# A change to a kernel

A Trainium2 kernel in Tile. Each change is traced through the code before it is run; then its result is given, and at the end why.

## The inputs

From the reference program:

~~~python
kernel_name = 'mk_macaron_d1_jaxref_r8_1a96ea'
~~~

The reference program's inputs, by name, type and shape:

~~~text
L0_attn_x: float32 [2, 1024, 128]
L0_attn_W_dkv: float32 [128, 32]
L0_attn_W_uk: float32 [32, 512]
L0_attn_W_uv: float32 [32, 512]
L0_attn_W_dq: float32 [128, 64]
L0_attn_W_uq: float32 [64, 512]
L0_attn_W_qr: float32 [64, 256]
L0_attn_W_kr: float32 [128, 32]
L0_attn_W_out: float32 [512, 128]
L0_attn_idx_wq: float32 [128, 256]
L0_attn_idx_wk: float32 [128, 64]
L0_attn_idx_w: float32 [4]
L0_attn_raw_delta: float32 [16]
L0_ffn_w_qkv: float32 [128, 384]
L0_ffn_w_o: float32 [128, 128]
L0_ffn_g1: float32 [128]
L0_ffn_b1: float32 [128]
L0_ffn_wg: float32 [128, 8]
L0_ffn_w1: float32 [8, 128, 512]
L0_ffn_bb1: float32 [8, 512]
L0_ffn_w2: float32 [8, 512, 128]
L0_ffn_bb2: float32 [8, 128]
L0_ffn_g2: float32 [128]
L0_ffn_b2: float32 [128]
~~~

## The kernel

This version passes the check below. Parts that the changes do not touch are left out, as marked.

~~~python
import math
from contextlib import ExitStack
import numpy as np
import concourse.bass as bass
import concourse.tile as tile
from concourse import mybir
from concourse.bass import ds, ts
from concourse.masks import make_identity
from concourse._compat import with_exitstack
F32 = mybir.dt.float32
BF16 = mybir.dt.bfloat16
I32 = mybir.dt.int32
U32 = mybir.dt.uint32
AF = mybir.ActivationFunctionType
ALU = mybir.AluOpType
AX = mybir.AxisListType
P = 128
B, L, D = 2, 1024, 128
NT = L // P
FH, FD = 16, 8
E, FF = 8, 512
NBLK = 15
NG = 4
H = 8
LW, NR = 64, 32
WIN = 79
SEG = P + WIN
ROW = 64
NEG = -1.0e30
SCALE_F = 1.0 / math.sqrt(FD)
SCALE_A = 96.0 ** -0.5
_C = {}
def _consts():
    cols = []
    def put(name, a):
        a = np.asarray(a, np.float64).reshape(P, -1).astype(np.float32)
        _C[name] = (sum(c.shape[1] for c in cols), a.shape[1])
        cols.append(a)
    p = np.arange(P)
    put("diag", np.where(p[None, :] > p[:, None], NEG, 0.0))
    put("tri", p[:, None] < p[None, :])
    put("diagt", np.where(p[None, :] < p[:, None], NEG, 0.0))
    _C["first"] = (0, sum(c.shape[1] for c in cols))
    theta = 1.0 / 10000.0 ** (2.0 * np.arange(16) / 32.0)
    t = np.arange(NT)[None, :] * P + p[:, None]
    tl = t + np.maximum(t - 63, 0)
    ra = (64 + NR // 2 * (p // 32 % 2)[:, None] + np.arange(NR // 2)) * theta[p % 16][:, None]
    lo = (p % 32 < 16)[:, None]
    put("ra", np.stack([np.where(lo, np.cos(ra), -np.sin(ra)), np.where(lo, np.sin(ra), np.cos(ra))], 2))
    put("rb", np.stack([np.where(lo, -np.sin(ra), -np.cos(ra)), np.where(lo, np.cos(ra), -np.sin(ra))], 2))
    put("rm", (p % 16)[:, None] == np.arange(16)[None, :])
    for nm, pos in (("q", t), ("l", tl)):
        ang = pos[:, :, None] * theta
        put("c" + nm, np.cos(ang))
        put("s" + nm, np.sin(ang))
    a = p // H
    c = np.arange(WIN)
    selm = np.where((p[None, :] // NR) != (a % 4)[:, None], NEG, 0.0)
    locm = np.where((c[None, :] >= a[:, None]) & (c[None, :] <= a[:, None] + 63), 0.0, NEG)
    loc0 = np.where(np.broadcast_to(c[None, :] < LW, (P, WIN)), 0.0, NEG)
    put("mg", np.concatenate([selm, locm, selm, locm], 1))
    put("m0", np.concatenate([selm, loc0, selm, loc0], 1))
    _C["set"] = (0, sum(c.shape[1] for c in cols))
    put("t4", (p[:, None] % 4) == np.arange(4)[None, :])
    put("g4", (p[:, None] // 4) == np.arange(32)[None, :])
    put("io32", np.broadcast_to(np.arange(NR), (P, NR)))
    put("eid", p // 3)
    put("past", np.where(p[None, :] > p[:, None], -3.0e38, 0.0))
    put("io8", np.broadcast_to(np.arange(8), (P, 8)))
    put("io8k", np.broadcast_to(np.tile(np.arange(8) * 128.0, 8), (P, 64)))
    e = np.arange(8)
    put("tri8", np.broadcast_to((e[None, :] < e[:, None]).reshape(-1), (P, 64)))
    put("blk", np.broadcast_to(np.repeat(np.arange(NBLK), 8), (P, NBLK * 8)))
    s = np.arange(96)
    cand = s[None, :] <= p[:, None] - LW
    fut = s[None, :] > np.maximum(p, 63)[:, None]
    put("f0", np.where(cand, 0.0, np.where(fut, -3.0e38, -3.3e38)))
    return np.concatenate(cols, 1)
_CST = _consts()
NC, NSET, NFST = _CST.shape[1], _C["set"][1], _C["first"][1]
@with_exitstack
def kernel_body(ctx: ExitStack, tc: tile.TileContext, x, W_dkv, W_uk, W_uv, W_dq, W_uq, W_qr, W_kr,
                        W_out, idx_wq, idx_wk, idx_w, raw_delta, w_qkv, w_o, g1, b1, wg, w1, bb1, w2, bb2,
                        g2, b2, cst, out, dbg=None):
    nc = tc.nc
    V, S, G, T, SP = nc.vector, nc.scalar, nc.gpsimd, nc.tensor, nc.sync
    def bc(ap, shape, *dims):
        for d_ in dims:
            ap = ap.unsqueeze(d_)
        return ap.broadcast_to(shape)
    def after(inst, last):
        tc.add_manual_dep(inst.ins, last.ins.name,
                          mybir.DependencyInfo(mybir.DependencyClass.Sync, mybir.DependencyReason.DATA), reason="group")
    c1 = ctx.enter_context(tc.tile_pool(name="c1", bufs=1))
    pb = ctx.enter_context(tc.tile_pool(name="pb", bufs=2))
    fa = ctx.enter_context(tc.tile_pool(name="fa", bufs=2))
    dr = ctx.enter_context(tc.tile_pool(name="dr", bufs=2, space=bass.MemoryType.DRAM))
    d1 = ctx.enter_context(tc.tile_pool(name="d1", bufs=1, space=bass.MemoryType.DRAM))
    ps = ctx.enter_context(tc.tile_pool(name="ps", bufs=2, space=bass.MemoryType.PSUM))
    TAG = {}
    KTB, QTB, GTB = 1, 2, 5
    BUFS = {"s": 2, "w": 1, "e": 1, "av": 1, "d": 2, "i": 1}
    state, turns = {"mid": False}, {}
    def free(tag, alone):
        if state["mid"]:
            return tag
        turns[tag] = turns.get(tag, -1) + 1
        return alone[turns[tag] % len(alone)]
    FT = "d"
    WT, XT = "dw", "i"
    PT = "i"
    ET = "e"
    EXPLN = "natural_log_exp_and_others"
    def bank(tag, dt=F32, n=512):
        tag = TAG.get(tag, tag)
        return ps.tile([P, n], dt, tag=tag, name="ps_" + tag, bufs=BUFS[tag])
    GROUPS = [[(0, 2, 1), (2, 2, 1), (4, 2, 1), (6, 2, 1)], [(0, 4, 0), (4, 4, 0)], [(0, 4, 0), (4, 4, 0)],
              [(0, 4, 0), (4, 2, 1), (6, 2, 1)]]
    ALL = [(a, t0, nt, dn) for a in range(4) for t0, nt, dn in GROUPS[a]]
    X = [pb.tile([P, NT, D], F32, tag="X", name=f"X{b}") for b in range(B)]
    def load_x(b, t0, nt):
        SP.dma_start(X[b][:, t0:t0 + nt, :], x[b, P * t0:P * (t0 + nt)].rearrange("(i p) d -> p i d", p=P))
    load_x(0, 0, 2)
    wqkv = fa.tile([P, 2 * D], F32, tag="hh", name="wqkv", bufs=1)
    S.dma_start(wqkv, w_qkv[:, 0:2 * D])
    first = fa.tile([P, 512], F32, tag="hp", name="first", bufs=1)
    S.dma_start(first[:, 0:NFST], cst[:, 0:NFST])
    C = c1.tile([P, NC - NSET], F32, name="C")
    def cc(name):
        o, n = _C[name]
        return C[:, o - NSET:o - NSET + n]
    idf = c1.tile([P, P], F32, name="idf")
    make_identity(nc, idf)
    idb = c1.tile([P, P], BF16, name="idb")
    kst = c1.tile([P, FH // 2, L], BF16, name="kst")
    qz = [[c1.tile([P, 4 * 512], BF16, name=f"qz{j}{n}") for n in range(2)] for j in range(2)]
    def quad(j, k, nt):
        return qz[j][k // 2 % 2][:, 0:4 * P * nt].rearrange("p (u t) -> p u t", u=4)
    onesr = fa.tile([2, L], BF16, tag="oT", name="onesr", bufs=1)
    V.memset(onesr, 1.0)
    zt = fa.tile([P, D], F32, tag="xbT", name="zt")
    V.memset(zt, 0.0)
    for m in range(8):
        G.memset(kst[:, m, :], 0.0)
    for n in range(2):
        for j in range(2):
            (V if n == j == 0 else G).memset(qz[j][n], 0.0)
    S.preload_act_table_set(EXPLN)
    wqk = c1.tile([P, 2, D], F32, name="wqk")
    for k in range(2):
        V.tensor_copy(wqk[:, k, :].rearrange("p (j d m) -> p j d m", j=2, d=FD),
                      wqkv[:, ts(k, D)].rearrange("p (m j d) -> p j d m", j=2, d=FD))
    V.tensor_copy(idb, idf)
    zb = zt.bitcast(BF16)
    qD, kD = {}, {}
    def parts(t0, nt):
        if (t0, nt) not in qD:
            qD[t0, nt] = q_ = d1.tile([7, 2, FD, FH // 2, P * nt], BF16, name=f"qD{t0}{nt}")
            kD[t0, nt] = d1.tile([2, 48, FH // 2, P * nt], BF16, name=f"kD{t0}{nt}")
            SP.dma_start(q_[6].rearrange("j d m (a t) -> (j d m) a t", t=256), bc(zb[:, 0:256], [P, nt // 2, 256], 1))
        return qD[t0, nt], kD[t0, nt]
    diagb = c1.tile([P, P], BF16, name="diagb")
    trib = c1.tile([P, P], BF16, name="trib")
    diagt = c1.tile([P, P], BF16, name="diagt")
    oneb = c1.tile([P, P], BF16, name="oneb")
    wv = c1.tile([P, D], F32, name="wv")
    wo = c1.tile([P, D], F32, name="wo")
    wgs = c1.tile([P, E], F32, name="wgs")
    g1b, b1b, g2b, b2b = (c1.tile([P, D], F32, name=n) for n in ("g1b", "b1b", "g2b", "b2b"))
    iwb = c1.tile([P, 4], F32, name="iwb")
    eb1 = c1.tile([P, 4 * E], F32, name="eb1")
    eb2 = c1.tile([E, D], F32, name="eb2")
    VP = FH * 9
    Vt = [c1.tile([P, NT * VP + 23], F32, name=f"Vt{b}") for b in range(B)]
    xs = [[d1.tile([NBLK * P, D], F32, name=f"xs{b}{g}") for g in range(2)] for b in range(B)]
    ysl = [[d1.tile([NBLK * P, D], F32, name=f"ysl{b}{g}") for g in range(2)] for b in range(B)]
    def prepare_stream():
        for j in range(2):
            SP.dma_start(kst[64 * j + 48:64 * j + 50, :, :], bc(onesr, [2, FH // 2, L], 1))
        load_x(0, 2, 2)
        yield 2.5
        SP.dma_start(wv, w_qkv[:, 2 * D:3 * D])
        V.tensor_copy(diagb, first[:, 0:P])
# ... lines 184 to 198 left out
        ebt = fa.tile([4 * E, P], F32, tag="xbT", name="ebt")
# ... lines 200 to 210 left out
    mgb = c1.tile([P, 2 * SEG], BF16, name="mgb")
    m0b = c1.tile([P, 2 * SEG], BF16, name="m0b")
    WA = c1.tile([P, 288], F32, name="WA")
    WB = c1.tile([P, 288], F32, name="WB")
    iwq = c1.tile([P, 256], F32, name="iwq")
    iwk = c1.tile([P, 2, 64], F32, name="iwk")
    Wvo = c1.tile([P, 2, D], F32, name="Wvo")
    ebs = c1.tile([P, FF + D], BF16, name="ebs")
    tabs = {}
    RM = c1.tile([P, NR // 2, 2, 16], F32, name="RM")
    for nm, n in (("q", NT), ("l", NT)):
        tabs[nm] = (c1.tile([P, n, 16], F32, name="ct" + nm), c1.tile([P, n, 16], F32, name="st" + nm))
    def setup(su):
        bbt = su.tile([E, FF + D], F32, name="bbt")
        SP.dma_start(bbt[:, 0:FF], bb1)
        SP.dma_start(bbt[:, FF:FF + D], bb2)
        bsp = su.tile([E, 3, FF + D], BF16, name="bsp")
# ... lines 228 to 233 left out
        Cs = su.tile([P, NSET - NFST], F32, name="Cs")
        SP.dma_start(Cs, cst[:, NFST:NSET])
        def cs(name):
            o, n = _C[name]
            return Cs[:, o - NFST:o - NFST + n]
# ... lines 239 to 245 left out
        dlt = su.tile([P, 17], F32, name="dlt")
# ... lines 247 to 250 left out
        dl = su.tile([P, 17], F32, name="dl")
# ... lines 252 to 254 left out
        cd = su.tile([P, 17], F32, name="cd")
        sd = su.tile([P, 17], F32, name="sd")
        pih = su.tile([P, 1], F32, name="pih")
        V.memset(pih, math.pi)
        S.activation(sd, dl, AF.Sin, scale=-2.0 * math.pi, bias=pih)
        after(S.preload_act_table_set(EXPLN), S.activation(cd, dl, AF.Sin, scale=-math.pi))
# ... lines 261 to 263 left out
        va = su.tile([64, NR // 2, 2], F32, name="va")
        vb = su.tile([64, NR // 2, 2], F32, name="vb")
# ... lines 266 to 270 left out
        for nm, n in (("q", NT), ("l", NT)):
# ... lines 272 to 274 left out
            tm = su.tile([P, n, 16], F32, name="tm" + nm)
            tn = su.tile([P, n, 16], F32, name="tn" + nm)
# ... lines 277 to 282 left out
        wdq = su.tile([P, 64], F32, name="wdq")
        SP.dma_start(wdq, W_dq)
        wuq = su.tile([64, 512], F32, name="wuq")
        SP.dma_start(wuq, W_uq)
        wqr = su.tile([64, 512], F32, name="wqr")
        SP.dma_start(wqr[:, 0:256], W_qr)
        wuk = su.tile([32, 512], F32, name="wuk")
        SP.dma_start(wuk, W_uk)
        wuv = su.tile([32, 512], F32, name="wuv")
        SP.dma_start(wuv, W_uv)
        wou = su.tile([64, H, D], F32, name="wou")
# ... lines 294 to 296 left out
        wdqT = su.tile([64, P], F32, name="wdqT")
        S.copy(wdqT, pt[0:64, 0:P])
        uqT = su.tile([64, H, 64], F32, name="uqT")
        pt = bank("d")
        for h in range(H):
            T.transpose(pt[0:64, ts(h, 64)], wuq[:, ts(h, 64)], idf[0:64, 0:64])
        S.copy(uqT.rearrange("p h c -> p (h c)"), pt[0:64, :])
        ukT = su.tile([64, H, 32], F32, name="ukT")
        uvT = su.tile([64, H, 32], F32, name="uvT")
        pt = bank("d")
        for h in range(H):
            T.transpose(pt[0:64, ts(h, 32)], wuk[:, ts(h, 64)], idf[0:32, 0:32])
            T.transpose(pt[0:64, ts(8 + h, 32)], wuv[:, ts(h, 64)], idf[0:32, 0:32])
        S.copy(ukT.rearrange("p h c -> p (h c)"), pt[0:64, 0:256])
        S.copy(uvT.rearrange("p h c -> p (h c)"), pt[0:64, 256:512])
        pt = bank("d")
        for h in range(H):
            T.matmul(pt[0:64, ts(h, 32)], uqT[:, h, :], ukT[:, h, :], start=True, stop=True)
        S.copy(wqr[:, 256:512], pt[0:64, 0:256])
        pt = bank("d")
        T.matmul(pt, wdqT, wqr, start=True, stop=True)
        S.copy(WA[:, 0:256], pt[:, 0:256])
        S.copy(WB[:, 0:256], pt[:, 256:512])
        pt = bank("d")
        for h in range(H):
            T.matmul(pt[ts(h % 4, 32), ts(h // 4, P)], uvT[:, h, :], wou[:, h, :], start=True, stop=True)
        S.copy(Wvo.rearrange("p a d -> p (a d)"), pt[:, 0:256])
    def norm(pairs, key, pool=fa):
        n = len(pairs)
        bs = pool.tile([P, 4, 6], F32, tag="bs" + key, name="bs", bufs=1)
        mv = pool.tile([P, 4, 2], F32, tag="mv" + key, name="mv", bufs=1)
        for k, (_, src) in enumerate(pairs):
            V.bn_stats(bs[:, k, :], src)
            V.bn_aggr(mv[:, k, :], bs[:, k, :])
        vr = pool.tile([P, 4], F32, tag="vr" + key, name="vr", bufs=1)[:, 0:n]
        y = pool.tile([P, 4], F32, tag="rs" + key, name="rs", bufs=1)[:, 0:n]
        t_ = pool.tile([P, 4], F32, tag="rt" + key, name="rt", bufs=1)[:, 0:n]
        V.tensor_scalar(vr, mv[:, 0:n, 1], 1e-5, None, ALU.add)
        V.tensor_scalar(y.bitcast(I32), vr.bitcast(I32), -0.5, 1597463007.0, ALU.mult, ALU.add)
        for _ in range(3):
# ... lines 337 to 342 left out
    def turned(dst, src, tag, n=4):
        pt_ = bank(tag)
        for i in range(n):
            T.transpose(pt_[:, ts(i, P)], src(i), idf)
        S.copy(dst[:, 0:P * n], pt_[:, 0:P * n])
    events, clock, pace = {}, [0.0], {}
    def mark(*ev):
        events[ev] = clock[0]
# ... lines 351 to 364 left out
    class Attend:
        def __init__(self, a):
            self.a, self.b = a, a % 2
            self.h = pb.tile([P, NT, D], F32, tag="h", name=f"h{a}")
            self.on = {}
        def project(self, t0, nt):
            b, h, n = self.b, self.h, P * nt
            norm([(h[:, i, :], X[b][:, i, :]) for i in range(t0, t0 + nt)], "p")
            hT = fa.tile([P, 512], F32, tag="hT", name="hT", bufs=1)
# ... lines 374 to 376 left out
            for which in (1, 0):
                pp = bank(PT)
                T.matmul(pp[:, 0:n], wqk[:, which, :], hT[:, 0:n], start=True, stop=True)
                if which or nt > 2:
                    sp_ = fa.tile([P, 3, 512], BF16, tag="sp", name="sp", bufs=1)
                o = 0 if which or nt > 2 else n
                sp, rr = sp_[:, :, o:o + n], pp[:, 0:n]
                S.copy(sp[:, 0, :], pp[:, 0:n])
                V.tensor_tensor(rr, rr, sp[:, 0, :], ALU.subtract)
                V.tensor_copy(sp[:, 1, :], rr)
# ... lines 387 to 397 left out
            for i in range(nt):
                T.matmul(pv[:, ts(i, P)], hT[:, ts(i, P)], wv, start=True, stop=True)
            S.copy(Vt[b][:, t0 * VP:(t0 + nt) * VP].rearrange("p (i h c) -> p i h c", i=nt, c=9)[:, :, :, 0:FD],
                   pv[:, 0:n].rearrange("p (i h d) -> p i h d", i=nt, d=FD))
            yield 1.5
        def keys(self, t0, nt, m0):
            for j in range(2):
                SP.dma_start(kst[64 * j:64 * j + 48, m0:m0 + 4, P * t0:P * (t0 + nt)], kD[t0, nt][j, :, m0:m0 + 4, :])
        def maxima(self, t0, nt, n_, k_):
# ... lines 407 to 409 left out
            mx = fa.tile([P, 2, 4, 4], F32, tag="mx", name="mx")[:, :, :, 0:nt]
# ... lines 411 to 427 left out
        def settle(self, t0, nt, j, q, mx):
# ... lines 429 to 431 left out
            mm = fa.tile([P, 2, 16], BF16, tag="mm", name="mm")[:, :, 0:4 * nt]
# ... lines 433 to 438 left out
            ms = fa.tile([16, 2, P], BF16, tag="ms", name="ms")
# ... lines 440 to 443 left out
        def weigh(self, t0, nt, n_, k_, before):
            j_, m0, N = n_ % 2, 4 * (n_ // 2), P * nt
            q = quad(j_, k_, nt)
            if t0 not in self.on:
                self.on[t0] = fa.tile([P, 4, FH, FD], F32, tag="on", name="on", bufs=2)
# ... lines 449 to 451 left out
            def values(j, off, prs, last):
                for u in range(4):
                    hh = 2 * (m0 + u) + j_
                    m_ = T.matmul(av[32 * u:32 * u + 32, off:N], Vt[self.b][:, VP * j + 9 * hh:VP * j + 9 * hh + 32], prs[u],
                                  start=(j == 0), stop=(j == nk - 1))
                    if u == 0:
                        after(m_, last)
            pend, m = None, 0
            for j in range(nk):
# ... lines 461 to 464 left out
                for u0 in range(0, 4, per):
# ... lines 466 to 471 left out
                    pr = fa.tile([P, 512], F32, tag="pr", name="pr", bufs=PRB)
# ... lines 473 to 486 left out
            oT = fa.tile([P, 512], F32, tag="oT", name="oT", bufs=OTB)
            S.copy(oT[:, 0:N], av[:, 0:N])
            def rest():
                po = bank(free("w", WT))
                for il in range(nt):
                    T.transpose(po[:, ts(il, P)], oT[:, ts(il, P)], idf)
                pv = po[:, 0:N].rearrange("p (i h c) -> p i h c", h=4, c=32)
                rz = fa.tile([P, 4, 4, 1], F32, tag="rz", name="rz")[:, 0:nt]
                V.reciprocal(rz, pv[:, :, :, 8:9])
                h1 = 2 * m0 + j_
                V.tensor_tensor(on[:, :, h1:h1 + 7:2, :], pv[:, :, :, 0:8], rz.broadcast_to([P, nt, 4, FD]), ALU.mult)
            self.rest = rest
        def close(self, t0, nt):
            h4, on = self.h[:, t0:t0 + nt, :], self.on[t0]
            oTn = fa.tile([P, 512], F32, tag="oTn", name="oTn", bufs=1)
            turned(oTn, lambda il: on[:, il].rearrange("p h d -> p (h d)"), ET, nt)
            pw = bank(ET)
            for il in range(nt):
                T.matmul(pw[:, ts(il, P)], oTn[:, ts(il, P)], wo, start=True, stop=True)
            hp = fa.tile([P, 4, D], F32, tag="hp", name="hp", bufs=1)[:, 0:nt]
            V.tensor_tensor(hp, pw[:, 0:P * nt].rearrange("p (i d) -> p i d", d=D), h4, ALU.add)
            norm([(hp[:, il, :], hp[:, il, :]) for il in range(nt)], "c")
            V.tensor_tensor(hp, hp, bc(g1b, [P, nt, D], 1), ALU.mult)
            V.tensor_tensor(h4, hp, bc(b1b, [P, nt, D], 1), ALU.add)
    class Experts:
        def __init__(self, att, t0, nt):
            self.nt, self.h = nt, att.h[:, t0:t0 + nt, :]
            self.xs, self.ysl = xs[att.b][t0 // 4], ysl[att.b][t0 // 4]
        def gate(self):
            h, NG = self.h, self.nt
            self.hT = hT1 = fa.tile([P, 512], F32, tag="oTn", name="hT1", bufs=1)
# ... lines 518 to 521 left out
            lg = fa.tile([P, 4, E], F32, tag="lg", name="lg", bufs=1)[:, 0:NG]
            V.tensor_copy(lg.rearrange("p i e -> p (i e)"), pg[:, 0:NG * E])
            self.lt = lt = fa.tile([P, 4, 8], F32, tag="lt", name="lt", bufs=1)[:, 0:NG]
            ix = fa.tile([P, 4, 8], U32, tag="ix", name="ix", bufs=1)[:, 0:NG]
# ... lines 526 to 528 left out
            fx = fa.tile([P, 4, 2], F32, tag="fx", name="fx", bufs=1)[:, 0:NG]
            V.tensor_copy(fx, ix[:, :, 0:2])
            self.oh = oh = fa.tile([P, 2, 4, E], F32, tag="oh", name="oh", bufs=1)[:, :, 0:NG]
# ... lines 532 to 534 left out
            self.wt = wt = pb.tile([P, 4, 2], F32, tag="wt", name="wt")[:, 0:NG]
# ... lines 536 to 540 left out
        def route(self):
            h, oh = self.h, self.oh
            ab = fa.tile([P, NG + 1, E], BF16, tag="ab", name="ab", bufs=1)
            V.memset(ab[:, NG, :], 0.0)
            V.tensor_tensor(ab[:, 0:NG, :], oh[:, 0], oh[:, 1], ALU.add)
            NE = NG * E
# ... lines 547 to 551 left out
            cn = fa.tile([P, NE + E], F32, tag="cn", name="cn", bufs=1)
            V.tensor_copy(cn, pc[:, 0:NE + E])
            g8 = fa.tile([P, E, 8], F32, tag="g8", name="g8", bufs=1)
            nb = fa.tile([P, E], F32, tag="nb", name="nb", bufs=1)
            sb = fa.tile([P, E], F32, tag="sb", name="sb", bufs=1)
# ... lines 557 to 565 left out
            self.sl = sl = pb.tile([P, 2, NG], I32, tag="sl", name="sl")
            slf = fa.tile([P, 2, NG], F32, tag="slf", name="slf", bufs=1)
# ... lines 568 to 570 left out
            be = fa.tile([P, NBLK, E], F32, tag="be", name="be", bufs=1)
            self.bi = bi = pb.tile([P, NBLK], I32, tag="bi", name="bi")
            bf = fa.tile([P, NBLK], F32, tag="bf", name="bf", bufs=1)
# ... lines 574 to 577 left out
            self.be = bsel = pb.tile([P, NBLK], BF16, tag="bsel", name="bsel")
# ... lines 579 to 583 left out
        def load1(self, kb):
            ev = SP.value_load(self.bi[0:1, kb:kb + 1], min_val=0, max_val=E - 1)
            xb = fa.tile([P, D], F32, tag="xb", name="xb", bufs=2)
            SP.dma_start(xb, self.xs[ts(kb, P), :])
            ew1 = fa.tile([P, FF], F32, tag="ew1", name="ew1", bufs=2)
            SP.dma_start(ew1, w1[ds(ev, 1)].rearrange("e p f -> p (e f)"))
            return kb, ev, xb, ew1
        def load2(self, ev):
            ew2 = fa.tile([P, 4, D], F32, tag="ew2", name="ew2", bufs=2)
            SP.dma_start(ew2, w2[ds(ev, 1)].rearrange("e (c p) d -> p (e c) d", p=P))
            return ew2
        def blocks(self, groups):
            order = [kb for grp in groups for kb in grp]
            nxt = self.load1(order[0])
            for grp in groups:
                hbs, evs = [], []
                for kb in grp:
# ... lines 601 to 606 left out
                    xbT = fa.tile([P, P], F32, tag="xbT", name="xbT")
# ... lines 608 to 613 left out
                    hb = fa.tile([P, FF], F32, tag="hb", name="hb", bufs=HBB)
                    last = S.copy(hb, ph)
                    hbs.append(hb)
                    yield COST["ex1"]
# ... lines 618 to 623 left out
                for n, (kb, hb) in enumerate(zip(grp, hbs)):
# ... lines 625 to 632 left out
                    yb = fa.tile([P, D], F32, tag="yb", name="yb")
# ... lines 634 to 636 left out
        def dense(self, late):
# ... lines 638 to 641 left out
            def take():
                k_[0] += 1
                return bank(banks[k_[0] % len(banks)])
            gw = fa.tile([P, 2, E], F32, tag="gw", name="gw", bufs=1)[:, 0:nt]
            g2_ = fa.tile([P, 2, E], F32, tag="gv", name="gv", bufs=1)[:, 0:nt]
# ... lines 647 to 652 left out
            gT = fa.tile([E, 2 * P], F32, tag="hp", name="gT", bufs=1)
# ... lines 654 to 657 left out
            self.hh = hh = fa.tile([P, 2, D], F32, tag="hd", name="hd", bufs=1)[:, 0:nt]
            V.tensor_tensor(hh, pw[:, 0:n].rearrange("p (i d) -> p i d", d=D), h, ALU.add)
            md = mid[0].md if late else None
            def loads(e):
                if late:
                    ew = md.tile([P, 16, ROW], F32, tag="Gt", name="ew", bufs=GTB).rearrange("p a c -> p (a c)")
                    ew1, ew2 = ew[:, 0:FF], ew[:, FF:2 * FF].rearrange("p (c d) -> p c d", d=D)
                else:
                    ew1 = fa.tile([P, FF], F32, tag="ew1", name="ew1", bufs=2)
                    ew2 = fa.tile([P, 4, D], F32, tag="ew2", name="ew2", bufs=2)
                SP.dma_start(ew1, w1[e])
                SP.dma_start(ew2, w2[e].rearrange("(c p) d -> p c d", p=P))
                return ew1, ew2
            def hidden():
                if late:
                    hb = md.tile([P, 16, ROW], F32, tag="Gt", name="hid", bufs=GTB).rearrange("p a c -> p (a c)")
                    return hb[:, 0:2 * n], hb[:, 512:512 + 2 * n]
                return [fa.tile([P, FF], F32, tag="hb", name="hb", bufs=HBB)[:, 0:2 * n] for _ in range(2)]
# ... lines 676 to 710 left out
        def combine(self):
            h, wt, sl, NG = self.h, self.wt, self.sl, self.nt
            self.hh = hh = fa.tile([P, 4, D], F32, tag="hh", name="hh", bufs=1)
            for i in range(NG):
                yk = []
                for k in range(2):
                    y_ = fa.tile([P, D], F32, tag=f"yk{k}", name="yk", bufs=1)
                    G.indirect_dma_start(out=y_, out_offset=None, in_=self.ysl,
                                         in_offset=bass.IndirectOffsetOnAxis(ap=sl[:, k, i:i + 1], axis=0))
                    yk.append(y_)
                V.scalar_tensor_tensor(hh[:, i, :], yk[0], wt[:, i, 0:1], h[:, i, :], ALU.mult, ALU.add)
                V.scalar_tensor_tensor(hh[:, i, :], yk[1], wt[:, i, 1:2], hh[:, i, :], ALU.mult, ALU.add)
        def last(self):
            hh, NG = self.hh, self.nt
            norm([(hh[:, i, :], hh[:, i, :]) for i in range(NG)], "e")
            V.tensor_tensor(hh, hh, bc(g2b, [P, NG, D], 1), ALU.mult)
            V.tensor_tensor(hh, hh, bc(b2b, [P, NG, D], 1), ALU.add)
            return hh
    outv = out.rearrange("b (i p) d -> b p i d", p=P)
    atts = {}
    def project_stream(groups):
        for c, (a, t0, nt, _) in enumerate(groups):
            if c >= 2:
                yield ("B", c - 2 + AHEAD)
            if a >= 2:
                yield ("M", a - 2, t0 + nt - 1)
                yield ("X", a - 2, 7)
            if t0 == 0:
                atts[a] = Attend(a)
            yield from atts[a].project(t0, nt)
            mark("P", c)
    def scores_stream(groups):
        k, pend = 0, None
        def settle():
            nonlocal pend
            if pend:
                pend[0].settle(*pend[0].tail)
                mark("Q", pend[1])
                pend = None
        for c, (a, t0, nt, _) in enumerate(groups):
# ... lines 751 to 772 left out
    def weigh_stream(groups):
        k, pend = 0, None
        def settle():
            nonlocal pend
            if pend:
                pend[0]()
                mark("W", pend[1])
                pend = None
        for a, t0, nt, _ in groups:
            for n in range(4):
                if ("Q", k) not in events:
                    settle()
                yield ("Q", k)
                if n == 0 and k >= 8:
                    yield ("C", k // 4 - 2)
                yield 2.0
                yield from atts[a].weigh(t0, nt, n, k, settle)
                settle()
                pend = atts[a].rest, k
                if n == 3:
                    settle()
                k += 1
    exps = {}
    def gate_stream(groups):
        for c, (a, t0, nt, dn) in enumerate(groups):
            yield ("W", 4 * c + 3)
            atts[a].close(t0, nt)
            mark("C", c)
            yield COST["close"]
            if c >= 2:
                yield ("K", c - 2)
            exps[c] = m_ = Experts(atts[a], t0, nt)
            m_.gate()
            yield COST["gate"]
            if dn:
                mark("T", c)
                yield ("D", c)
            else:
                m_.route()
                yield COST["route"]
                mark("R", c)
    def put(c, a, t0, nt):
        b = a % 2
        hh = exps[c].last()
        xg = X[b][:, t0:t0 + nt, :]
        if a < 2:
            V.tensor_tensor(xg, hh, xg, ALU.add)
        else:
            V.tensor_tensor(hh, hh, xg, ALU.add)
            SP.dma_start(outv[b, :, t0:t0 + nt, :], hh)
        yield 4.0
        for i in range(t0, t0 + nt):
            mark("X", a, i)
    def expert_stream(groups):
        yield ("S",)
        for c, (a, t0, nt, dn) in enumerate(groups):
            if not dn:
                yield ("R", c)
                yield from exps[c].blocks(CUT)
                exps[c].combine()
                mark("K", c)
                yield COST["comb"]
                yield from put(c, a, t0, nt)
    def dense_stream(groups):
        for c, (a, t0, nt, dn) in enumerate(groups):
            if dn:
                yield ("T", c)
                yield from exps[c].dense(None if a < 2 else LATE[c == len(groups) - 1])
                mark("D", c)
                mark("K", c)
                yield from put(c, a, t0, nt)
    tab = [d1.tile([L, NR, ROW], F32, name=f"tab{b}") for b in range(B)]
    qd = [d1.tile([L, H, 96], F32, name=f"qd{b}") for b in range(B)]
    od = [d1.tile([L, H, 32], F32, name=f"od{b}") for b in range(B)]
    class Middle:
        def __init__(self, md):
            self.md = md
            self.kl = {}
            self.kiT = [md.tile([P, L], F32, name="kiT", bufs=1)] * B
            self.xT = {}
            self.mu = md.tile([P, P + 32], F32, name="muz", bufs=1)
            self.qi = md.tile([P, 2, 2, P], F32, name="qi", bufs=1)
            G.memset(self.mu, 0.0)
            G.memset(self.qi, 0.0)
        def rotate(self, dst, src, ct, st, n):
            md = self.md
            ta = md.tile([P, 9, 2, 16], F32, tag="rta", name="rta", bufs=1)[:, 0:n]
            tb = md.tile([P, 9, 2, 16], F32, tag="rtb", name="rtb", bufs=1)[:, 0:n]
            V.tensor_tensor(ta, src, bc(ct, [P, n, 2, 16], 1, 1), ALU.mult)
            for j in range(2):
                V.tensor_tensor(tb[:, :, j, :], src[:, :, 1 - j, :], bc(st, [P, n, 16], 1), ALU.mult)
            V.tensor_tensor(dst[:, :, 0, :], ta[:, :, 0, :], tb[:, :, 0, :], ALU.subtract)
            V.tensor_tensor(dst[:, :, 1, :], ta[:, :, 1, :], tb[:, :, 1, :], ALU.add)
        def front(self, b, i):
            md, kiT = self.md, self.kiT[b]
            xn = md.tile([P, D], F32, tag="xn", name="xn", bufs=1)
            norm([(xn, X[b][:, i, :])], "m", md)
            xT = self.xT[b, i] = md.tile([P, P], F32, tag="xT", name="xT", bufs=2)
            pt_ = bank(FT)
            T.transpose(pt_[:, 0:P], xn, idf)
            S.copy(xT, pt_[:, 0:P])
            yield 2.0
            pi = bank(FT)
            T.matmul(pi[:, 0:P], iwk.rearrange("p a c -> p (a c)"), xT, start=True, stop=True)
            S.copy(kiT[:, ts(i, P)], pi[:, 0:P])
            pa = bank(FT)
            T.matmul(pa[:, 0:288], xT, WA, start=True, stop=True)
            mu = md.tile([P, 288], F32, tag="mu", name="mu", bufs=1)
            S.activation(mu, pa[:, 0:288], AF.Abs)
            S.activation(mu, mu, AF.Exp, scale=-1.0)
            S.activation(mu, mu, AF.Ln, bias=1.0)
            V.scalar_tensor_tensor(mu, pa[:, 0:288], 0.0, mu, ALU.max, ALU.add)
            yield 2.0
            pq = bank(FT)
            T.matmul(pq[:, 0:288], xT, WB, start=True, stop=True)
            qr = md.tile([P, H, 96], F32, tag="qr", name="qr", bufs=1)
            kl = md.tile([P, 2, 64], F32, tag="kl", name="kl", bufs=1)
            S.copy(qr[:, :, 32:64], pq[:, 0:256].rearrange("p (h c) -> p h c", c=32))
            S.copy(kl[:, 0, 0:32], pq[:, 256:288])
            m4 = mu.rearrange("p (h j f) -> p h j f", j=2, f=16)
            rs_ = md.tile([P, 9, 2, 16], F32, tag="rs_", name="rs_", bufs=1)
            self.rotate(rs_, m4, tabs["q"][0][:, i, :], tabs["q"][1][:, i, :], 9)
            G.tensor_copy(qr[:, :, 0:32], rs_[:, 0:8].rearrange("p h j f -> p h (j f)"))
            self.rotate(qr[:, :, 64:96].rearrange("p h (j f) -> p h j f", f=16), m4[:, 0:8],
                        tabs["l"][0][:, i, :], tabs["l"][1][:, i, :], 8)
            V.tensor_copy(kl[:, 0, 32:64], rs_[:, 8].rearrange("p j f -> p (j f)"))
            V.tensor_copy(kl[:, 1, :], kl[:, 0, :])
            V.tensor_copy(self.mu[:, 32:64], mu[:, 256:288])
            SP.dma_start(qd[b][ts(i, P)], qr)
            yield 2.0
            pm_ = bank(FT)
            for a in range(2):
                T.transpose(pm_[:, ts(a, P)], self.mu[:, 32 * (1 - a):32 * (1 - a) + P], idf)
            muT = md.tile([P, 2, P], F32, tag="muT", name="muT", bufs=1)
            V.tensor_copy(muT.rearrange("p a c -> p (a c)"), pm_[:, 0:2 * P])
            for a in range(2):
                tr = md.tile([P, 16, ROW], F32, tag="tr", name="tr", bufs=1)
                pr_ = bank(FT)
                T.matmul(pr_, muT[:, a, :], RM.rearrange("p r j f -> p (r j f)"),
                         start=True, stop=True)
                S.copy(tr[:, :, 0:32], pr_.rearrange("p (r c) -> p r c", c=32))
                V.tensor_copy(tr[:, :, 32:64], bc(kl[:, 0, 0:32], [P, 16, 32], 1))
                SP.dma_start(tab[b][ts(i, P), 16 * a:16 * a + 16, :], tr)
                yield 2.0
            pt_ = bank(FT)
            T.transpose(pt_[:, 0:P], kl.rearrange("p a c -> p (a c)"), idf)
            KL = self.kl[b, i] = md.tile([P, 64 + P], F32, tag="KL", name="KL", bufs=KLB)
            S.copy(KL[:, 64:64 + P], pt_[:, 0:P])
            if i:
                V.tensor_copy(KL[:, 0:64], self.kl[b, i - 1][:, P:64 + P])
            yield 1.0
        def index(self, b, i):
            md, kiT = self.md, self.kiT[b]
            W = 96 if i == 0 else P * i + 64
            pi = bank("i")
            for k in range(2):
                T.matmul(pi[:, ts(k, P)], iwq[:, ts(k, P)], self.xT[b, i], start=True, stop=True)
            qi = self.qi
            for r in range(2):
                (S.copy if r else V.tensor_copy)(qi[64 * r:64 * r + 64, r], pi[64 * r:64 * r + 64, 0:256].rearrange("p (k c) -> p k c", c=P))
            acc = md.tile([P, L], F32, tag="acc", name="acc", bufs=1)
            for hh in range(4):
                for k0 in range(0, W, 512):
                    n = min(512, W - k0)
                    pi = bank("i")
                    T.matmul(pi[:, 0:n], qi[:, hh % 2, hh // 2, :], kiT[:, k0:k0 + n], start=True, stop=True)
                    R = md.tile([P, 512], F32, tag="R", name="R", bufs=1)
                    S.activation(R[:, 0:n], pi[:, 0:n], AF.Relu)
                    if hh == 0:
                        V.tensor_scalar(acc[:, k0:k0 + n], R[:, 0:n], iwb[:, 0:1], None, ALU.mult)
                    else:
                        V.scalar_tensor_tensor(acc[:, k0:k0 + n], R[:, 0:n], iwb[:, hh:hh + 1], acc[:, k0:k0 + n],
                                               ALU.mult, ALU.add)
                    yield 1.0
            if i == 0:
                V.tensor_tensor(acc[:, 0:W], acc[:, 0:W], cc("f0"), ALU.add)
            else:
                v_ = acc[:, W - P:W]
                V.tensor_tensor(v_, v_, cc("past"), ALU.add)
            iu = md.tile([P, NR], U32, tag="iu", name="iu")
            for r in range(4):
                v8 = md.tile([P, 8], F32, tag="v8", name="v8")
                V.max(v8, acc[:, 0:W])
                V.max_index(iu[:, ts(r, 8)], v8, acc[:, 0:W])
                if r < 3:
                    V.match_replace(acc[:, 0:W], v8, acc[:, 0:W], -3.4e38)
                yield 1.0 + W / 500
            fi = md.tile([P, NR], F32, tag="fi", name="fi")
            V.scalar_tensor_tensor(fi, iu, float(NR), cc("io32"), ALU.mult, ALU.add)
            f4 = md.tile([P, 4, NR], F32, tag="f4", name="f4", bufs=1)
            V.tensor_tensor(f4, bc(fi, [P, 4, NR], 1), bc(cc("t4"), [P, 4, NR], 2), ALU.mult)
            pi = bank("i")
            T.matmul(pi[:, 0:32], f4.rearrange("p a r -> p (a r)"), cc("g4"), start=True, stop=True)
            ia = md.tile([P, 32], I32, tag="ia", name="ia", bufs=4)
            V.tensor_copy(ia, pi[:, 0:32])
            self.ias[b, i] = ia
            yield 1.0
        def gather(self, b, i):
            md, ia = self.md, self.ias[b, i]
            Gh = [md.tile([P, 16, ROW], F32, tag="Gt", name="Gt", bufs=GTB) for _ in range(2)]
            tabf = tab[b][0:P * (i + 1)].rearrange("l r c -> (l r) c")
            for k in range(32):
                G.indirect_dma_start(out=Gh[k // 16][:, k % 16, :], out_offset=None, in_=tabf,
                                     in_offset=bass.IndirectOffsetOnAxis(ap=ia[:, k:k + 1], axis=0))
            return Gh
        def queries(self, b, i):
            md = self.md
            ql = md.tile([P, NT, 64], F32, tag="ql", name="ql", bufs=1)
            src = qd[b][ts(i, P)].rearrange("(k t) h c -> (t h) k c", k=8)
            qs = md.tile([P, NT, 64], F32, tag="qs", name="qs", bufs=1)
            SP.dma_start(qs, src[:, :, 0:64])
            SP.dma_start(ql, src[:, :, 32:96])
            vl = md.tile([WIN, 8, 32], F32, tag="vl", name="vl")
            tv = tab[b][0:1, 0, 32:64]
            RS = NR * ROW
            if i == 0:
                SP.dma_start(vl[:, 0:4, :], bass.AP(tv.tensor, tv.offset, [[RS, WIN], [0, 4], [1, 32]]))
                SP.dma_start(vl[:, 4:8, :], bass.AP(tv.tensor, tv.offset + RS, [[RS, WIN], [16 * RS, 4], [1, 32]]))
            else:
                SP.dma_start(vl, bass.AP(tv.tensor, tv.offset + (P * i - 63) * RS,
                                         [[RS, WIN], [16 * RS, 8], [1, 32]]))
            return qs, ql, vl
        def turn(self, qs, ql):
            md = self.md
            qsT = md.tile([P, 8, 64], F32, tag="qsT", name="qsT", bufs=QTB)
            pt_ = bank("d")
            for k in range(4):
                T.transpose(pt_[:, ts(k, P)], qs[:, 2 * k:2 * k + 2, :].rearrange("p k c -> p (k c)"), idf)
            q3 = qsT.rearrange("p (k e) (g c) -> p k e g c", e=2, g=2)
            p3 = pt_.rearrange("p (k g o c) -> p k g o c", k=4, g=2, o=2)
            for o in range(2):
                for e in range(2):
                    copy = S.copy if e else V.tensor_copy
                    copy(q3[64 * o:64 * o + 64, :, e], p3[64 * e:64 * e + 64, :, :, o])
            qlT = md.tile([P, 4, P], F32, tag="qlT", name="qlT", bufs=QTB)
            turned(qlT.rearrange("p k c -> p (k c)"), lambda k: ql[:, 2 * k:2 * k + 2, :].rearrange("p k c -> p (k c)"), "d")
            return qsT, qlT
        def keysT(self, Gh, kp):
            pk = bank("d")
            for k in range(4):
                g0 = 4 * (4 * (kp // 2) + kp % 2 + 2 * (k // 2)) + 2 * (k % 2)
                T.transpose(pk[:, ts(k, P)], Gh[g0 // 16][:, g0 % 16:g0 % 16 + 2, :].rearrange("p g c -> p (g c)"), idf)
            KT = self.md.tile([P, 4, P], F32, tag="KT", name="KT", bufs=KTB)
            S.copy(KT.rearrange("p k c -> p (k c)"), pk)
            return KT
        def scores(self, b, i, kp, KT, qsT, qlT, zs):
            md, KL = self.md, self.kl[b, i]
            sc = bank("d")
            m_ = m0b if (i == 0 and kp < 2) else mgb
            T.matmul(sc[:, 0:2 * SEG], idb, m_, start=True, stop=False)
            for u in range(2):
                k = 4 * (kp // 2) + kp % 2 + 2 * u
                ws = max(16 * k + 1, 0 if i else 64)
                for g_ in range(4):
                    r, o = 64 * (g_ % 2), 32 * g_
                    T.matmul(sc[o:o + 32, u * SEG:u * SEG + P], qsT[r:r + 64, k, ts(g_ // 2, 32)], KT[r:r + 64, 2 * u + g_ // 2, :],
                             start=False, stop=False)
                r = 64 * (k % 2)
                T.matmul(sc[:, u * SEG + P:(u + 1) * SEG], qlT[r:r + 64, k // 2, :], KL[r:r + 64, ws:ws + WIN],
                         start=False, stop=(u == 1))
            mx2 = md.tile([P, 2], F32, tag="mx2", name="mx2")
            sc3 = sc[:, 0:2 * SEG].rearrange("p (u n) -> p u n", n=SEG)
            V.tensor_reduce(mx2, sc3, AX.X, ALU.max)
            V.tensor_scalar(mx2, mx2, -SCALE_A, None, ALU.mult)
            pe = md.tile([P, 2, SEG], F32, tag="pe", name="pe", bufs=2)
            for u in range(2):
                S.activation(pe[:, u, :], sc3[:, u, :], AF.Exp, bias=mx2[:, u:u + 1], scale=SCALE_A,
                             accum_out=zs[:, 4 * (kp // 2) + kp % 2 + 2 * u:4 * (kp // 2) + kp % 2 + 2 * u + 1])
            return pe
        def values(self, kp, Gh, vl, pe, os_):
            md = self.md
            pp = bank("d")
            for u in range(2):
                T.transpose(pp[:, ts(u, P)], pe[:, u, 0:P], idf)
                T.transpose(pp[0:WIN, ts(2 + u, P)], pe[:, u, P:SEG], idf)
            pT = md.tile([P, 2, P], F32, tag="pT", name="pT", bufs=1)
            V.tensor_copy(pT.rearrange("p u c -> p (u c)"), pp[:, 0:256])
            pL = md.tile([WIN, 2, P], F32, tag="pL", name="pL", bufs=1)
            S.copy(pL.rearrange("p u c -> p (u c)"), pp[0:WIN, 256:512])
            po = pp
            for u in range(2):
                k = 4 * (kp // 2) + kp % 2 + 2 * u
                T.matmul(po[:, ts(u, 32)], pL[:, u, :], vl[:, k, :], start=True, stop=False)
                for q_ in range(4):
                    T.matmul(po[32 * q_:32 * q_ + 32, ts(u, 32)], pT[:, u, 32 * q_:32 * q_ + 32],
                             Gh[k // 4][:, 4 * k % 16 + q_, 32:64], start=False, stop=True)
            k = 4 * (kp // 2) + kp % 2
            V.tensor_copy(os_[:, k:k + 3:2, :], po[:, 0:64].rearrange("p (k c) -> p k c", c=32))
        def part(self, b, i, os_, zs):
            V.reciprocal(zs, zs)
            V.tensor_tensor(os_, os_, bc(zs, [P, 8, 32], 2), ALU.mult)
            SP.dma_start(od[b][ts(i, P)].rearrange("(k t) h c -> (t h) k c", k=8), os_)
        def finish(self, b, i):
            md, Xb = self.md, X[b]
            oi = md.tile([P, H * 32], F32, tag="oi", name="oi", bufs=1)
            SP.dma_start(oi, od[b][ts(i, P)].rearrange("t h c -> t (h c)"))
            pt_ = bank("d")
            for a in range(2):
                T.transpose(pt_[:, ts(a, P)], oi[:, ts(a, P)], idf)
            onT = md.tile([P, 2, P], F32, tag="onT", name="onT", bufs=1)
            S.copy(onT.rearrange("p a c -> p (a c)"), pt_[:, 0:256])
            px = bank("d")
            for a in range(2):
                T.matmul(px[:, 0:D], onT[:, a, :], Wvo[:, a, :], start=(a == 0), stop=(a == 1))
            V.tensor_tensor(Xb[:, i, :], px[:, 0:D], Xb[:, i, :], ALU.add)
        ias = {}
    mid = []
    def setup_stream():
        yield 20.0
        with tc.tile_pool(name="su", bufs=1) as su:
            setup(su)
        mid.append(Middle(ctx.enter_context(tc.tile_pool(name="md", bufs=2, reuse_waits="tile"))))
        mark("S")
    def front_stream(batches):
        yield ("S",)
        k = 0
        for b in batches:
            for i in range(NT):
                yield ("X", b, i)
                if b != batches[0]:
                    yield ("I", batches[0], NT - 1)
                if k >= 2:
                    yield ("I", batches[(k - 2) // 8], (k - 2) % 8)
                if k >= KLB:
                    yield ("L", batches[(k - KLB) // 8], (k - KLB) % 8)
                yield from mid[0].front(b, i)
                mark("F", b, i)
                k += 1
    def index_stream(batches):
        k = 0
        for b in batches:
            for i in range(NT):
                yield ("F", b, i)
                if k >= 3:
                    yield ("G", batches[(k - 3) // 8], (k - 3) % 8)
                yield from mid[0].index(b, i)
                mark("I", b, i)
                k += 1
    def attend_stream(batches):
# ... lines 1112 to 1115 left out
        def step(new=None):
# ... lines 1117 to 1122 left out
            if turned_:
                q, kp, KT = turned_
                scored = (q, kp, m_.scores(q["b"], q["i"], kp, KT, q["qs"], q["ql"], q["z"]))
                if kp == 3:
                    mark("L", q["b"], q["i"])
# ... lines 1128 to 1136 left out
        def close():
            q = done.pop(0)
            m_.finish(q["b"], q["i"])
            mark("M", q["b"], q["i"])
        def flush():
            while turned_ or scored:
                yield from step()
            while done:
                yield 2.0
                close()
        for b in batches:
            for i in range(NT):
# ... lines 1149 to 1156 left out
                q["o"] = m_.md.tile([P, 8, 32], F32, tag="os_", name="os_", bufs=2)
                q["z"] = m_.md.tile([P, 8], F32, tag="zs", name="zs", bufs=2)
# ... lines 1159 to 1165 left out
    PRB, HBB = 4, 5
    AHEAD = 1
    LATE = [("i", "e"), ("s", "w", "i", "e")]
    CUT = [range(k, k + 5) for k in range(0, NBLK, 5)]
    KLB = 4
    LAG, SKEW, OTB = 2, 2, 1
    PACE = {1: 1.0, 2: 1.0, 3: 1.0, 4: 1.0, 5: 1.0, 6: 1.0, 7: 1.0, 8: 1.0, 9: 1.0, 10: 1.0}
    COST = {"mx": 0.8, "wg": 0.8, "close": 9.0, "gate": 5.0, "route": 12.0, "comb": 8.0, "ex1": 3.5, "ex2": 2.0, "dn1": 3.0, "dn2": 2.5, "kp": 4.0, "kq": 3.0}
    ab = [q for q in ALL if q[0] < 2 or not dbg]
# ... lines 1175 to 1189 left out
_INS = ['L0_attn_x', 'L0_attn_W_dkv', 'L0_attn_W_uk', 'L0_attn_W_uv', 'L0_attn_W_dq', 'L0_attn_W_uq', 'L0_attn_W_qr',
# ... lines 1191 to 1193 left out
_OUTS = [((2, 1024, 128), 'float32')]
def kernel(**inputs):
# ... lines 1196 to 1202 left out
    for name in _INS:
        a = _np.ascontiguousarray(inputs[name])
        arrays[f"in_{name}_dram"] = a
        args.append(nc.dram_tensor(f"in_{name}_dram", a.shape, _mybir.dt.from_np(a.dtype), kind="ExternalInput").ap())
    arrays["in_cst_dram"] = _CST
    args.append(nc.dram_tensor("in_cst_dram", _CST.shape, _mybir.dt.from_np(_CST.dtype), kind="ExternalInput").ap())
    for i, (shape, dtype) in enumerate(_OUTS):
        dt = _mybir.dt.from_np(_np.dtype(dtype))
        args.append(nc.dram_tensor(f"out_{i}_dram", shape, dt, kind="ExternalOutput").ap())
# ... lines 1212 to 1217 left out
~~~

## The check

Each version is built for the chip and then run in the instruction-level simulator with its race detector on. The run must end, and the outputs must be finite and agree with the reference within bounds. A version can fail by a data race, a semaphore race, a deadlock, NaN or inf, wrong values, a read of memory that it has not written, or a refusal by the build. The simulator fills memory that was never written with NaN and refuses most reads of bytes that still belong to an earlier tile. Tile gives a tile its slot at its first write; tiles of one tag take their slots in the order in which the code first writes them, while other ready work may be reordered; a deadlock over slots is found when the kernel is built. The race detector takes semaphore waits and drains, with what follows from them, as order. Queue order serves between TensorE's matmuls and transposes, except in the row-tile case below; on another engine it does not order a compute instruction's write after an earlier compute instruction's read, whatever the distance. It also counts as data races, when nothing orders them, two engines on one PSUM bank and 32-partition quadrant, reads included; two matmuls from different row tiles of one tiling mode into one bank and quadrant; and two Pool instructions in which different Q7 cores both read or both write the same 16 partitions, the cores being counted from each operand's start partition. A wait on an engine's compute instruction covers its earlier compute instructions. Most reads of SBUF or PSUM bytes last written under another tensor's name are refused, padding included.

## Change 1, to the kernel above

~~~diff
--- before.py
+++ after.py
@@ -98,7 +98,7 @@
     d1 = ctx.enter_context(tc.tile_pool(name="d1", bufs=1, space=bass.MemoryType.DRAM))
     ps = ctx.enter_context(tc.tile_pool(name="ps", bufs=2, space=bass.MemoryType.PSUM))
     TAG = {}
-    KTB, QTB, GTB = 1, 2, 5
+    KTB, QTB, GTB = 1, 2, 4
     BUFS = {"s": 2, "w": 1, "e": 1, "av": 1, "d": 2, "i": 1}
     state, turns = {"mid": False}, {}
     def free(tag, alone):
@@ -852,6 +852,9 @@
             self.xT = {}
             self.mu = md.tile([P, P + 32], F32, name="muz", bufs=1)
             self.qi = md.tile([P, 2, 2, P], F32, name="qi", bufs=1)
+            self.turns, self.qsT = 0, [md.tile([P, 8, 2, 64], F32, name=f"qsT{n}", bufs=1) for n in range(2)]
+            for q_ in self.qsT:
+                G.memset(q_, 0.0)
             G.memset(self.mu, 0.0)
             G.memset(self.qi, 0.0)
         def rotate(self, dst, src, ct, st, n):
@@ -994,16 +997,17 @@
             return qs, ql, vl
         def turn(self, qs, ql):
             md = self.md
-            qsT = md.tile([P, 8, 64], F32, tag="qsT", name="qsT", bufs=QTB)
+            self.turns += 1
+            qsT = self.qsT[self.turns % 2]
             pt_ = bank("d")
             for k in range(4):
                 T.transpose(pt_[:, ts(k, P)], qs[:, 2 * k:2 * k + 2, :].rearrange("p k c -> p (k c)"), idf)
-            q3 = qsT.rearrange("p (k e) (g c) -> p k e g c", e=2, g=2)
+            q3 = qsT.rearrange("p (k e) o (g c) -> p k e o g c", e=2, g=2)
             p3 = pt_.rearrange("p (k g o c) -> p k g o c", k=4, g=2, o=2)
             for o in range(2):
                 for e in range(2):
                     copy = S.copy if e else V.tensor_copy
-                    copy(q3[64 * o:64 * o + 64, :, e], p3[64 * e:64 * e + 64, :, :, o])
+                    copy(q3[64 * o:64 * o + 64, :, e, o], p3[64 * e:64 * e + 64, :, :, o])
             qlT = md.tile([P, 4, P], F32, tag="qlT", name="qlT", bufs=QTB)
             turned(qlT.rearrange("p k c -> p (k c)"), lambda k: ql[:, 2 * k:2 * k + 2, :].rearrange("p k c -> p (k c)"), "d")
             return qsT, qlT
@@ -1024,8 +1028,8 @@
                 k = 4 * (kp // 2) + kp % 2 + 2 * u
                 ws = max(16 * k + 1, 0 if i else 64)
                 for g_ in range(4):
-                    r, o = 64 * (g_ % 2), 32 * g_
-                    T.matmul(sc[o:o + 32, u * SEG:u * SEG + P], qsT[r:r + 64, k, ts(g_ // 2, 32)], KT[r:r + 64, 2 * u + g_ // 2, :],
+                    o = 32 * g_
+                    T.matmul(sc[o:o + 32, u * SEG:u * SEG + P], qsT[:, k, g_ % 2, ts(g_ // 2, 32)], KT[:, 2 * u + g_ // 2, :],
                              start=False, stop=False)
                 r = 64 * (k % 2)
                 T.matmul(sc[:, u * SEG + P:(u + 1) * SEG], qlT[r:r + 64, k // 2, :], KL[r:r + 64, ws:ws + WIN],
~~~

### Trace

1. The hunks in order.
- Hunk 1: `KTB, QTB, GTB = 1, 2, 4` takes tag "Gt" in pool md from five slots to four. Its users are `gather`, and `loads` and `hidden` in `dense` when `late`.
- Hunk 2: `Middle.__init__` gains a counter `self.turns` and two tiles "qsT0"/"qsT1" of [128, 8, 2, 64] fp32, with a Pool memset each.
- Hunk 3: `turn` takes `self.qsT[self.turns % 2]` instead of a tile of tag "qsT", and writes index `o` of a new axis.
- Hunk 4: the four `g_` matmuls in `scores` contract 128 partitions, with `qsT[:, k, g_ % 2, ...]` and `KT[:, ...]`.

2. Space. A Gt tile has 16·64·4 = 4096 bytes per partition, so one slot fewer frees 4096. The old qsT was 8·64·4 = 2048 bytes times QTB = 2, which is 4096. The new pair is 8·2·64·4 = 4096 each, 8192 in all. Net: −4096 − 4096 + 8192 = 0 bytes. All sizes are multiples of 32, so padding adds nothing.

3. Names and first writes. "qsT0" and "qsT1" are distinct names without a tag and with bufs=1, in the style of `qz{j}{n}`, so they do not share a slot. The list comprehension uses `md`, the constructor's argument. `self.turns` is an attribute and leaves the outer dict `turns` alone. `Middle` is built once, by the `mid.append` after pool su is closed; the memsets inherit the waits on su's bytes just as those of `muz` and `qi` do. GpSimd may write SBUF, and both memsets start at partition 0, so each Q7 core keeps its own 16 partitions.

4. Shapes in `turn`. (k e)=8 gives k=4, e=2; then o=2; (g c)=64 gives g=2, c=32. `q3[64*o:64*o+64, :, e, o]` is [64, 4, 2, 32]. `p3[64*e:64*e+64, :, :, o]` is p, k=4, g=2, c=32, the same.
First trip o=0, e=0: VectorE writes partitions 0–63, even k, half 0. o=0, e=1: ScalarE writes odd k there. o=1: partitions 64–127, half 1. After four copies every k has half 0 on partitions 0–63 and half 1 on 64–127. The complements, half 1 on 0–63 and half 0 on 64–127, are touched by no copy and keep the memset's zero for every trip, since each turn writes the same places. VectorE's input is one PSUM tensor, which is legal.

5. Does the longer contraction give the old product? g_=0: `qsT[:, k, 0, 0:32]` has data on 0–63 and zeros on 64–127; the old read was rows 0–63, columns 0:32. g_=1: half 1, columns 0:32, data on 64–127, zeros below; the old r was 64. g_=3: half 1, columns 32:64, KT index 2u+1. The extra terms are 0 times the other half of KT. Is that half finite? `keysT` does four full 128×128 transposes and copies all 512 columns to KT; each `Gh` slice there is [128, 2, 64] and is filled by indirect gathers of whole 64-element rows. The `tab` rows have columns 0:32 and 32:64 both written in `front`. KT was already read in both halves over the four g_. The zeros add exactly nothing, and the values stay.

6. PSUM and row tiles. The identity matmul opens the bank with `start=True` over 2·207 = 414 columns and all four quadrants. The g_ matmuls then accumulate, each on quadrant g_. M is 32, and output partitions 32·g_ name the column tile. Their row tile is now the whole array. Each set of four is followed by the qlT matmul of 64 rows at r = 64·(k % 2). Could two row tiles of one mode meet in one bank? For kp=0, k is 0 and 2, so r=0 for both u; for kp=1, k is 1 and 3, r=64 for both; kp=3: 5 and 7, r=64. Within a bank the 64×128 instructions share one row tile. The g_ ones are 128×32, all with row start 0. So the change removes the alternating 64-row tiles and adds none; `values` already puts 128-row, 32-column matmuls behind 128-column ones. Going by the Trainium skill's page on PSUM, which names different row tiles of one tiling mode as the TensorE collision, none arises.

7. Does manual rotation lose an order that the pool gave? The pool would have held turn n+2 until scores of n had read. Now trace order decides: were `turn` for n+2 traced before `scores(n, kp=3)`, that read would see newer data. `attend_stream` is partly left out. The passing code limits it, though: `turn` n+2 would put its qs transposes in one "d" bank, whose copies wait for a qsT slot, and its ql transposes in the other, whose copy waits for a qlT slot (QTB=2). Both slots would hang on `scores(n)`, whose own `sc = bank("d")` is later in the order, and "d" has two banks. That would have been a slot deadlock before. Hence at most two turns are live, and turns 1, 2, 3 use tiles 1, 0, 1 with scores of turn 1 traced before turn 3. The write after read (TensorE read, VectorE/ScalarE write) is on one tile, and Tile adds that wait. Memset to copy and memset to matmul get theirs as well.

8. GTB=4 during the middle layer. A pair per i takes two slots, so two pairs fit. kp 0 and 1 read `Gh[0]`, kp 2 and 3 `Gh[1]` (`g0` peaks at 4·(4+1+2)+2 = 30, so index 1). If a third pair is traced early, its DMAs wait for pair 1's release, and they hold no PSUM bank meanwhile. Pair 1's readers need only "d" banks, KT, pe and vl, none of which depends on the third pair. It is slower, not circular.

9. GTB=4 in late dense. GROUPS[2] has dn=0 in both groups, so only a=3's (4,2,1) and (6,2,1) come here. Each expert takes one Gt tile for weights and one for hidden. The twin path uses `bufs=2` for ew1/ew2 and HBB=5 at two per hidden, so two weight tiles and two hidden ones suffice there: 2+2 = 4. The loop itself is left out.
Could these mix with gathers badly? Suppose dense held three slots, all waiting for a later hidden; then `Gh[1]` could not be placed, while `keysT(kp=2)` precedes `values(kp=1)` in the "d" order. That would be a cycle. It needs b=1's gathers still running beside a=3's dense. `project_stream` waits for `("M", 1, 5)` before t0=4, and for `("M", 1, 7)` before t0=6; only tiles 6 and 7 could overlap the first dense group, and project, scores and weigh of that group stand in between. No printed line shows three such holds. The suspicion stays open but has no evidence.

10. Weighing. Shapes, zeros, names, bytes and row tiles all close. The riskiest new access is the reuse of `self.qsT[self.turns % 2]`, closed by the trace order that step 7 draws from the passing code. What remains is a build-time slot deadlock on Gt with four slots, behind lines left out. The forecast is that the version passes, with deadlock as the chief alternative.

Verdict before the run: it passes the check (chance of passing: 83 in 100).

### Result

The version passed the check.

## Why change 1 passed

A near version deadlocked:

~~~text
DeadlockException: Deadlock detected!
Tile ab_11079 (needed by I-11080, InstMemset from kernel.py::544) is waiting for a slot of tag 'ab' (without tag= or offset=, a tile's tag is its name) of pool 'fa' (bufs=1); all of that tag's slots are held by ab_7976.
Tile qsT_670 (needed by I-672, InstMemset from kernel.py::857) is waiting for a slot of tag 'qsT' (without tag= or offset=, a tile's tag is its name) of pool 'md' (bufs=1); all of that tag's slots are held by qsT_669.
Tile ps_d_3019 (needed by I-3020, InstMatmult from kernel.py::1026) is waiting for a slot of tag 'd' of pool 'ps' (bufs=2); all of that tag's slots are held by ps_d_2880, ps_d_3012.
[cut]
~~~

From that version to this one:

~~~diff
--- before.py
+++ after.py
@@ -853,5 +853,5 @@
             self.mu = md.tile([P, P + 32], F32, name="muz", bufs=1)
             self.qi = md.tile([P, 2, 2, P], F32, name="qi", bufs=1)
-            self.turns, self.qsT = 0, [md.tile([P, 8, 2, 64], F32, name="qsT", bufs=1) for _ in range(2)]
+            self.turns, self.qsT = 0, [md.tile([P, 8, 2, 64], F32, name=f"qsT{n}", bufs=1) for n in range(2)]
             for q_ in self.qsT:
                 G.memset(q_, 0.0)
~~~

The place most easily broken is the lifetime of the two persistent query tiles. `Middle.__init__` makes both in one list, and `turn` picks `self.qsT[self.turns % 2]`, so each must keep its own slot until the last `scores` that reads it. `name=f"qsT{n}"` with `bufs=1` gives two names, so two tags of one slot each.

The rule comes from the language and the message: without `tag=` or `offset=`, "a tile's tag is its name". In the near version both tiles were named `qsT`, so two tiles shared one slot. The message says `qsT_670`, needed by the memset I-672, waits for the slot held by `qsT_669`. That slot is freed only after the last access of `qsT_669`. The first `turn` sets `self.turns` to 1 and writes element 1, which is `qsT_670`; uses of the other tile come later in trace order. The waits on `ps_d_3019` and `ab_11079` likely follow from this. The cycle was found at build, so that version has no program.

The values hold because the copies never write the complement halves: the `G.memset(q_, 0.0)` zeros stay and cancel the extra 64 rows of the full contraction. KT is written whole. Space is even: 4096 bytes freed from Gt and 4096 from the old pair, against 8192 added.

On a chip. No chip run of this version is shown, and a pass in the simulator leaves that open.

The trace in hindsight. The forecast was right. Step 3 decided it: "distinct names without a tag and with bufs=1, ... do not share a slot", the very thing the near version lacks. It did not say that equal names would deadlock.

Step 8 is false in "need only "d" banks, KT, pe and vl": `scores` and `values` also use `qsT`, `qlT`, `KL`, `mx2`, `zs`, `pT`, `pL` and `os_`. None of these depends on the third gather pair, so its conclusion stands.

Steps 7 and 9 lean on left-out lines of `attend_stream` and `dense`. The pass settles their open doubts for this build: four Gt slots do not deadlock, and the reuse of the two tiles raised no race and no wrong values.

To carry over. When a change swaps rotating pool tiles for persistent ones made in a list with `bufs=1`, check that each has its own name or tag, and that the halves kept at zero are written by nothing after the memset.
